# A change to a kernel

A Trainium2 kernel in raw Bass. Each change is traced through the code before it is run; then its result is given, and at the end why.

## The inputs

The reference program's inputs, by name, type and shape:

~~~text
x: float32 [128, 32, 512]
cond_128: float32 [128, 128]
fside_S_0: float32 [32]
L0_cond_W0: float32 [128, 128]
L0_cond_b0: float32 [128]
L0_cond_W1: float32 [128, 128]
L0_cond_b1: float32 [128]
L0_cond_W2: float32 [128, 8]
L0_cond_b2: float32 [8]
L0_cond_weight: float32 [8, 32, 32, 1]
L0_cond_bias_k: float32 [8, 32]
L0_ffn_A: float32 [4, 16, 512]
L0_ffn_B: float32 [4, 512, 16]
L0_ffn_Wr: float32 [4, 512]
L1_cond_weight: float32 [32, 8, 9]
L1_cond_c_weight: float32 [32, 128]
L1_ffn_w_gate: float32 [1376, 512]
L1_ffn_w_up: float32 [1376, 512]
L1_ffn_w_down: float32 [512, 1376]
~~~

## The kernel

This version passes the check below. Parts that the changes do not touch are left out, as marked.

~~~python
from contextlib import ExitStack
import numpy as np
import concourse.bass as bass
from concourse import mybir
ALU = mybir.AluOpType
ACT = mybir.ActivationFunctionType
AX = mybir.AxisListType
F32 = mybir.dt.float32
F16 = mybir.dt.float16
I32 = mybir.dt.int32
U16 = mybir.dt.uint16
RMAX = bass.bass_isa.ReduceOp.max
ds = bass.ds
P = 128
BATCH, CHAN, H = 128, 32, 512
TOK = BATCH * CHAN
TILES = TOK // P
BPT = P // CHAN
GT = 8
GROUPS = TILES // GT
SUP = 4
KTAP, PAD = 9, 4
KUP = 64.0
KT = H // P
EXP_N, TOPK, RANK, MIX_K = 4, 2, 16, 8
ER = EXP_N * RANK
AWN = ER + EXP_N
SCALE = 16.0 / 4.0
INNER = 1376
MT = -(-INNER // P)
INNER_P = MT * P
LAST = INNER - (MT - 1) * P
NC = 512
CHUNKS = TOK // NC
HALF = TOK // 2
BLK = 32
# ... lines 37 to 41 left out
WUP = 1024.0
VDN = 1.0 / 16.0
SIG_ONE = 65536.0
def constants():
# ... lines 46 to 50 left out
    before = np.broadcast_to((j < e).astype(np.float32).reshape(1, -1), (P, EXP_N * EXP_N))
    after = np.broadcast_to((j > e).astype(np.float32).reshape(1, -1), (P, EXP_N * EXP_N))
# ... lines 53 to 59 left out
def pick1(ap, i):
    if isinstance(i, int):
        return ap[:, i]
    one = ap[:, ds(i, 1)]
    return one.rearrange("p a b -> p (a b)") if len(one.shape) == 3 else one.rearrange("p a b c -> p (a b) c")
class Chain:
    def __init__(self, eng, sem):
        self.eng, self.sem, self.base, self.n = eng, sem, 0, 0
# ... lines 68 to 73 left out
    def then(self, ins):
        self(ins)
        self.settle()
# ... lines 77 to 79 left out
    def iteration(self, start, i, per):
        self.base, self.n = start + i * per, 0
    def end(self, start, count, per):
        assert self.n == per, (self.n, per)
        self.base, self.n = start + count * per, 0
def build(nc, a, out):
    with ExitStack() as ctx:
# ... lines 87 to 92 left out
        KB = 1024
        WT = 8 * INNER_P * 2
        O_A, O_B, O_WG, O_WU = 0, 64 * KB, 128 * KB, 128 * KB + WT
# ... lines 96 to 109 left out
        wgT = at(O_WG, [8, INNER_P], F16)
        wuT = at(O_WU, [8, INNER_P], F16)
        wdT = view(wd_region, 0, [MT, 2, H], F16)
        wdT8 = view(wd_region, 0, [MT, 8, P], F16)
        xT = at(O_B, [8, TOK], F16)
# ... lines 115 to 180 left out
        prep_a, prep_b = prep_buffers(wd_region, 0), prep_buffers(arena, O_A + 48 * KB)
# ... lines 182 to 186 left out
        gbuf = at(O_A, [2, TOK], F32)
        ubuf = at(O_A, [2, TOK], F32)
# ... lines 189 to 192 left out
        nv = at(O_WG, [2, HALF], F32)
# ... lines 194 to 221 left out
        gS = sb("gS", [P, MT], F32)
        uS = sb("uS", [P, MT], F32)
# ... lines 224 to 233 left out
        vm = sb("vm", [P, 4], F32)
        vmq = sb("vmq", [P, 2], U16)
        st2 = sb("st2", [P, 2], F32)
        ident = cst[:, C_ID:C_ID + P]
        bank = [ctx.enter_context(nc.psum_tensor(f"bank{i}", [P, 512], F32)) for i in range(8)]
        X, G, S, U, O = range(5)
        SC, INV, ZP, NSC, NINV = 0, 1, 2, 3, 4
        def par(which, col):
            return rg[:, which, col:col + 1]
# ... lines 243 to 273 left out
        s_x1o = sem("x1_stored")
        s_cv = sem("conv_done")
        s_cve = sem("conv_evacuated")
# ... lines 277 to 288 left out
        s_par = sem("range_known")
        s_vm = sem("largest_gate")
        s_vma = sem("largest_gate_act")
        xq_q = sem("x_quantised")
        xq_v = sem("x_integer")
        xq_hi = sem("x_high")
        xq_lo = sem("x_low")
        xq_t = sem("x_turned")
        xq_ed = sem("x_turned_copied_dve")
        xq_ea = sem("x_turned_copied_act")
        g_mm = sem("gate_mm")
        g_ev = sem("gate_evacuated")
        g_st = [sem(f"gate_stored{i}") for i in range(2)]
        g_rd = sem("gate_reduced")
        u_mm = sem("up_mm")
        u_ev = sem("up_evacuated")
        u_st = [sem(f"up_stored{i}") for i in range(2)]
        u_rd = sem("up_reduced")
# ... lines 307 to 311 left out
        s_pr = sem("gated_ready")
        s_pst = [sem(f"gated_stored{i}") for i in range(2)]
# ... lines 314 to 323 left out
        s_dmm = sem("down_mm")
        s_dev = sem("down_evacuated")
        s_x1i = [sem(f"x1_loaded{i}") for i in range(2)]
        s_out = [sem(f"out_stored{i}") for i in range(2)]
        N_SMALL = 15
        N_SLOT = ((MT + 1) // 2, MT // 2)
# ... lines 330 to 335 stand in the diff
            eng.sem_inc(s_none, 1)
        block = ctx.enter_context(nc.Block())
        @block.sync
        def _(sp):
            def small(dst, src):
                sp.dma_start(dst, src).then_inc(s_load, 16)
# ... lines 342 to 364 left out
            with sp.Fori(0, GROUPS - 1) as g:
                sp.wait_ge(s_y0, (g + 1) * GT)
                sp.dma_start(xin, x_v[:, ds((g + 1) * GT, GT), :]).then_inc(s_xin, 16)
                sp.wait_ge(s_x1, (g + 1) * GT + 2)
                sp.dma_start(rows[:, ds(g * GT, GT), :], xres).then_inc(s_x1o, 16)
                sp.wait_ge(s_lo0, g * 2 + 2)
                sp.wait_ge(s_x1o, g * 16 + 16)
                sp.dma_start(xres, x_v[:, ds((g + 1) * GT, GT), :]).then_inc(s_xres, 16)
                for s in range(2):
                    settle_wait(sp, (wn_used[s], g + 2))
                    sp.dma_start(wn[:, s], wg_v[ds(g * 2 * P + (2 + s) * P, P), :]).then_inc(wn_in[s], 16)
            sp.wait_ge(s_x1, GROUPS * GT + 2)
            sp.dma_start(rows[:, (GROUPS - 1) * GT:, :], xres).then_inc(s_x1o, 16)
# ... lines 378 to 384 left out
            sp.wait_ge(xq_q, CHUNKS)
            for s in range(2):
                sp.sem_inc(g_st[s], 16)
            def load_units(m):
                settle_wait(sp, (wn_used[0], m + U0 + 1))
                sp.dma_start(wn[:, 0], wu_v[ds(m * P, P), :]).then_inc(wn_in[0], 16)
                settle_wait(sp, (wn_used[1], m + U1 + 1))
                sp.dma_start(wn3[:, 1], wd_v[:, :, ds(m * P, P)]).then_inc(wn_in[1], 16)
            def load_last_units():
                sp.wait_ge(wn_used[0], MT - 1 + U0 + 1)
                sp.dma_start(wn[0:LAST, 0], wu_v[(MT - 1) * P:INNER, :]).then_inc(wn_in[0], 16)
                sp.wait_ge(wn_used[1], MT - 1 + U1 + 1)
                sp.dma_start(wn3[:, 1, :, 0:LAST], wd_v[:, :, (MT - 1) * P:INNER]).then_inc(wn_in[1], 16)
            gd_v, ud_v, sd_v, od_v = (t.rearrange("m p t -> p m t") for t in (gd, ud, sd, od))
            def store_gate(m, slot):
# ... lines 400 to 438 stand in the diff
            sp.wait_ge(s_pst[1], 16 + 16 * MT)
            sp.wait_ge(u_rd, 2 + MT)
            sp.sem_inc(s_pos[0], 16)
            sp.sem_inc(s_pos[1], 16)
            def load_factors(m, half):
                sp.dma_start(pin[:, half], pick1(sd_v, m)[:, half * HALF:(half + 1) * HALF])\
                    .then_inc(s_pin[half], 16)
                sp.dma_start(uin[:, half], pick1(ud_v, m)[:, half * HALF:(half + 1) * HALF])\
# ... lines 447 to 464 left out
            def load_chunk(c, slot):
                src = od_v[:, :, c * NC:(c + 1) * NC] if isinstance(c, int) else od_v[:, :, ds(c * NC, NC)]
                sp.dma_start(pd[:, slot].rearrange("p (m t) -> p m t", m=MT), src).then_inc(s_din[slot], 16)
# ... lines 468 to 476 left out
            sp.wait_ge(s_par, 5)
            sp.sem_inc(s_out[0], 16)
            sp.sem_inc(s_out[1], 16)
# ... lines 480 to 490 left out
            for s in range(2):
                sp.wait_ge(s_out[s], 16 + 16 * (CHUNKS // 2))
        @block.vector
        def _(dve):
# ... lines 495 to 501 left out
            ch(V.memset(wbd.rearrange("p a b c -> p (a b c)"), 0.0))
            ch(V.memset(st2[:, :], -3.0e38))
            V.memset(ones[:, :], 1.0).then_inc(s_zero, 1)
            ch.settle()
            dve.sem_inc(s_zero, 1)
            for s in range(2):
# ... lines 508 to 514 stand in the diff
            dve.sem_inc(s_sq, 1)
            dve.sem_inc(s_v2, 4)
            dve.sem_inc(s_dv, 1)
            dve.sem_inc(s_dev, 4)
            dve.wait_ge(s_load, 16 * N_SMALL)
            V.tensor_copy(id16[:, :], ident).then_inc(s_ev, 1)
# ... lines 521 to 523 left out
            V.tensor_copy(awT.rearrange("p a b -> p (a b)"), bank[1][:, 0:KT * AWN]).then_inc(s_ev, 1)
# ... lines 525 to 531 left out
            V.tensor_reduce(smx[:, 0:1], bank[7][:, 0:MIX_K], AX.X, ALU.max, negate=True).then_inc(s_ev, 1)
# ... lines 533 to 549 left out
            def power_of_two(dst, src):
                V_i = src.bitcast(I32)
                ch.then(V.tensor_scalar(dst.bitcast(I32), V_i, 0x7F800000, None, ALU.bitwise_and))
            dve.wait_ge(s_wdn, 16)
            ch.then(V.tensor_reduce(dR[:, :], wdnat, AX.X, ALU.max, apply_absolute_value=True))
            ch.then(V.tensor_scalar(dR[:, :], dR[:, :], 1.0 / WMAX, TINY, ALU.mult, ALU.max))
            power_of_two(dS[:, :], dR[:, :])
# ... lines 557 to 563 stand in the diff
                blocks = [NB, BLK]
                def b(v):
                    return v.unsqueeze(2).broadcast_to([P] + blocks)
                dve.wait_ge(wn_in[slot], (u + 1) * 16)
                ch.then(V.tensor_reduce(wsc[:, 0], w.rearrange("p (b k) -> p b k", k=BLK), AX.X, ALU.max,
                                        apply_absolute_value=True))
                ch.then(V.tensor_scalar(wsc[:, 1], wsc[:, 0], 1.0 / WMAX, TINY, ALU.mult, ALU.max))
                ch.then(V.reciprocal(wsc[:, 2], wsc[:, 1]))
                last = V.tensor_tensor(wi.rearrange("p (b k) -> p b k", k=BLK),
                                       w.rearrange("p (b k) -> p b k", k=BLK), b(wsc[:, 2]), ALU.mult)
                if clear:
                    ch.then(last)
                    pad = wn[LAST:P, 0] if slot == 0 else wn[:, 1].rearrange("p (t i) -> p t i", t=KT)[:, :, LAST:P]
                    last = V.memset(pad, 0.0)
                last.then_inc(wn_used[slot], 1)
                dve.wait_ge(wn_used[slot], u + 2)
                ch(V.tensor_scalar(wi, wi, MAGIC, MAGIC, ALU.add, ALU.subtract))
# ... lines 581 to 587 stand in the diff
                    ch.then(V.tensor_tensor(wsc[:, 3].rearrange("p (t b) -> p t b", t=KT),
                                            wsc[:, 1].rearrange("p (t b) -> p t b", t=KT),
                                            dR[:, :].unsqueeze(2).broadcast_to([P, KT, NB // KT]), ALU.mult))
                ch.then(V.tensor_tensor(wi.rearrange("p (b k) -> p b k", k=BLK),
                                        wi.rearrange("p (b k) -> p b k", k=BLK), b(wsc[:, 3]), ALU.mult))
                dve.wait_ge(hl_turned[slot], u + 1)
                ch.then(V.tensor_copy(wsp[:, slot, 0:H], wi))
                V.tensor_tensor(wsp[:, slot, H:2 * H], wi, wsp[:, slot, 0:H], ALU.subtract)\
                    .then_inc(hl_ready[slot], 1)
            dve.wait_ge(s_wk, 16 * 16)
            for half in range(2):
                for j in range(BPT):
                    r = slice(CHAN * j, CHAN * (j + 1))
                    src = wk[r].rearrange("p o k -> p k o")
# ... lines 602 to 618 left out
            Z_STEPS, G_STEPS = 2, 12
# ... lines 620 to 649 left out
            def add_delta(g):
# ... lines 651 to 654 left out
                for s in range(2):
                    settle_wait(dve, (s_hi0, g * 2 + s + 1))
                    ts = slice(s * SUP, (s + 1) * SUP)
                    V.tensor_tensor(xl0[:, ts, PAD:PAD + H], xres[:, ts], xh0[:, ts, PAD:PAD + H], ALU.subtract)\
                        .then_inc(s_lo0, 1)
            def y_range(g, s):
                dve.wait_ge(s_cve, g * GT + s * SUP + SUP + 2)
                at_ = g * GT + s * SUP
                v = y1[:, at_:at_ + SUP] if isinstance(g, int) else y1[:, ds(at_, SUP)]
                col = slice(g * 2 + s, g * 2 + s + 1) if isinstance(g, int) else ds(g * 2 + s, 1)
# ... lines 665 to 671 left out
            PER = Z_STEPS + G_STEPS + 4 + 2 * PREP_G
# ... lines 673 to 687 left out
            def known_range(which, n, k=None):
# ... lines 689 to 693 left out
                dve.sem_inc(s_st, 1)
# ... lines 695 to 706 left out
                ch.then(V.tensor_scalar(par(which, ZP), par(which, ZP), MAGIC, None, ALU.subtract))
                if k is not None:
                    ch.then(V.tensor_scalar(par(which, INV), par(which, INV), k, None, ALU.mult))
                ch.then(V.tensor_scalar(par(which, NSC), par(which, SC), -1.0, None, ALU.mult))
                ch.then(V.tensor_scalar(par(which, NINV), par(which, INV), -1.0, None, ALU.mult))
            known_range(X, 2 * GROUPS)
            dve.sem_inc(s_par, 1)
            ch.then(V.tensor_scalar(gS[:, :], gS[:, :], par(X, SC), 1.0 / (WUP * VDN), ALU.mult, ALU.mult))
# ... lines 715 to 769 stand in the diff
            V.tensor_scalar(vm[:, 0:1], vmq[:, 0:1], -1.0, par(G, ZP), ALU.mult, ALU.add).then_inc(s_vm, 1)
            dve.wait_ge(s_vma, 2)
            ch.then(V.tensor_scalar(vmq[:, 1:2], vm[:, 1:2], SIG_ONE, None, ALU.mult))
            ch.then(V.tensor_tensor(vm[:, 2:3], vm[:, 0:1], vmq[:, 1:2], ALU.mult))
            ch.then(V.tensor_scalar(st[:, S, 0:1], vm[:, 2:3], -1.0, None, ALU.mult))
            def gated(m, half):
                n = m * 2 + half
                dve.wait_ge(s_gq, n + 1)
                dve.wait_ge(s_pst[half], m * 16 + 16)
                V.tensor_scalar(nv[:, half], gq, -1.0, par(G, ZP), ALU.mult, ALU.add).then_inc(s_nv, 1)
                dve.wait_ge(s_sig, n + 1)
                V.tensor_scalar(sq, sig, SIG_ONE, None, ALU.mult).then_inc(s_sq, 1)
# ... lines 782 to 798 stand in the diff
            known_range(S, 0, k=vm[:, 3:4])
            dve.wait_ge(u_rd, 2 + MT)
            known_range(U, MT)
            dve.sem_inc(s_par, 2)
            def product(m, half):
                n = m * 2 + half
                dve.wait_ge(s_q2, n * 2 + 1)
                V.tensor_scalar(vg, qg[:, half], par(S, ZP), None, ALU.subtract).then_inc(s_v2, 1)
                dve.wait_ge(s_q2, n * 2 + 2)
                V.tensor_scalar(vu, qu[:, half], par(U, ZP), None, ALU.subtract).then_inc(s_v2, 1)
                settle_wait(dve, (s_v2, n * 2 + 2 + 4), (s_pos[half], m * 16 + 16))
                col = slice(n, n + 1) if isinstance(n, int) else ds(n, 1)
                V.tensor_tensor_reduce(prod[:, half], vg, vu, 1.0, st2[:, 1:2], ALU.mult, ALU.max,
                                       st2[:, 1:2]).then_inc(s_po, 1)
                dve.wait_ge(s_po, n + 1)
                ch(V.tensor_reduce(st_lo[:, col], prod[:, half], AX.X, ALU.min))
# ... lines 815 to 824 left out
            dve.sem_inc(s_par, 1)
            def d_integer(c, s):
                dve.wait_ge(s_dq, c + 1)
                dve.wait_ge(s_dhi, c + 1)
                V.tensor_scalar(vd, qd, par(O, ZP), VDN, ALU.subtract, ALU.mult).then_inc(s_dv, 1)
# ... lines 830 to 839 left out
            def d_room(pair, s):
                dve.wait_ge(s_x1i[s], pair * 16 + 16)
                dve.wait_ge(s_out[s], pair * 16 + 16)
            dve.wait_ge(s_par, 5)
            d_integer(0, 0)
            for t in range(KT):
                ch.then(V.tensor_scalar(dgS[:, :], ident, dS[:, t:t + 1], None, ALU.mult))
                dve.sem_inc(s_dg, 1)
# ... lines 848 to 856 left out
            for s in range(2):
                d_room((CHUNKS - 2) // 2, s)
                d_out(CHUNKS - 2 + s, s)
        @block.scalar
        def _(act):
            A = nc.scalar
            act.wait_ge(s_zero, 2)
            for j in range(BPT):
                for g in range(4):
                    r = 8 * g
# ... lines 867 to 873 stand in the diff
            act.sem_inc(u_ev, 4)
            act.sem_inc(s_dhi, 1)
            for s in range(2):
                act.sem_inc(wt_copied[s], 1)
            act.wait_ge(s_pe, PE_AT["h1"])
            A.activation(h1T, bank[5][:, 0:P], ACT.Gelu, bias=b01[:, 0:1]).then_inc(s_act, 1)
            act.wait_ge(s_pe, PE_AT["h2"])
            A.activation(h2T, bank[6][:, 0:P], ACT.Gelu, bias=b01[:, 1:2]).then_inc(s_act, 1)
# ... lines 882 to 884 left out
            def copy_weights(u, slot, dst):
                settle_wait(act, (hl_turned[slot], u + 2))
                A.activation(dst, bank[4 + slot][:, :].bitcast(F16).rearrange("p (a b) -> p a b", a=8), ACT.Copy)\
                    .then_inc(wt_copied[slot], 1)
            def y0_out(g):
                for t in range(GT):
# ... lines 891 to 893 left out
                    A.activation(y0T[:, t % 2], bank[t % 2][:, :], ACT.Copy).then_inc(s_y0e, 1)
            def gates_exp(g):
                act.wait_ge(s_d4, g + 1)
                A.activation(gate_t[:, 5, 0:GT * EXP_N], gate_t[:, 4, 0:GT * EXP_N], ACT.Exp).then_inc(s_exp, 1)
            def gmid_out(g):
                for h in range(2):
                    act.wait_ge(s_gt, g * 2 + h + 1)
                    A.activation(gmidT[0:ER, h * SUP:(h + 1) * SUP].rearrange("p a b -> p (a b)"),
                                 bank[4 + h][0:ER, :], ACT.Copy).then_inc(s_gte, 1)
            def x1_high(g):
                for s in range(2):
                    act.wait_ge(s_x1, g * GT + s * SUP + SUP + 2)
                    ts = slice(s * SUP, (s + 1) * SUP)
                    A.activation(xh0[:, ts, PAD:PAD + H], xres[:, ts], ACT.Copy).then_inc(s_hi0, 1)
            def conv_out(g, t):
                settle_wait(act, (s_cv, g * GT + t + 1))
                tile = g * GT + t
                bias = ctxcol[:, tile:tile + 1] if isinstance(g, int) else ctxcol[:, ds(tile, 1)]
                A.activation(pick1(y1, tile), bank[t % 2][:, :], ACT.Identity, bias=bias, scale=1.0 / KUP)\
                    .then_inc(s_cve, 1)
# ... lines 914 to 932 left out
            def x_quant(c):
                settle_wait(act, (xq_v, c + 1))
                v = y1[:, c * SUP:(c + 1) * SUP] if isinstance(c, int) else y1[:, ds(c * SUP, SUP)]
                A.activation(xq, v.rearrange("p a b -> p (a b)"), ACT.Identity, bias=par(X, ZP), scale=par(X, INV))\
                    .then_inc(xq_q, 1)
            def x_high(c, s):
                act.wait_ge(xq_v, c + 2)
# ... lines 940 to 991 stand in the diff
                act.wait_ge(s_nv, n + 1)
                A.activation(gq, graw[:, half], ACT.Identity, bias=par(G, ZP), scale=par(G, INV)).then_inc(s_gq, 1)
            def gate_sigmoid(m, half):
                n = m * 2 + half
                act.wait_ge(s_nv, n + 2)
                act.wait_ge(s_sq, n + 1)
                A.activation(sig, nv[:, half], ACT.Sigmoid, scale=par(G, NSC)).then_inc(s_sig, 1)
# ... lines 999 to 1015 stand in the diff
                    act.wait_ge(s_pin[half], m * 32 + 32)
                    act.wait_ge(s_v2, m * 4 + half * 2 + 2)
                    A.activation(qg[:, half], pin[:, half], ACT.Identity, bias=par(S, ZP), scale=par(S, NINV))\
                        .then_inc(s_q2, 1)
                    A.activation(qu[:, half], uin[:, half], ACT.Identity, bias=par(U, ZP), scale=par(U, INV))\
                        .then_inc(s_q2, 1)
            act.wait_ge(s_par, 5)
            with act.Fori(0, CHUNKS // 2) as i:
                for s in range(2):
# ... lines 1025 to 1027 left out
                    A.activation(qd, pd[:, s], ACT.Identity, bias=par(O, ZP), scale=par(O, INV)).then_inc(s_dq, 1)
                    act.wait_ge(s_dv, c + 2)
                    act.wait_ge(s_dmm, c * SUP + SUP)
                    A.activation(hd[:, s, 0:CH], vd, ACT.Copy).then_inc(s_dhi, 1)
        @block.gpsimd
        def _(pool):
            G_ = nc.gpsimd
            pc = Chain(pool, pch)
            def load(dst, src, signal):
                pool.dma_start(dst, src).then_inc(signal, 16)
# ... lines 1038 to 1075 left out
        def _(pe):
            T = nc.tensor
            for s in range(2):
                pe.sem_inc(hl_turned[s], 1)
            pe.sem_inc(xq_t, 2 * SUP)
            pe.sem_inc(s_dmm, 2 * SUP)
# ... lines 1082 to 1086 left out
            T.transpose(bank[0][:, 0:P], cond, ident).then_inc(s_pe, 1)
            for t in range(KT):
                last = T.transpose(bank[1][:, t * AWN:(t + 1) * AWN], aw[0:AWN, t * P:(t + 1) * P],
                                   cst[0:AWN, C_ID:C_ID + AWN])
            last.then_inc(s_pe, 1)
            for t in range(4):
                last = T.transpose(bank[2][0:ER, t * P:(t + 1) * P], bnat[:, t], ident)
            last.then_inc(s_pe, 1)
            for t in range(2):
                last = T.transpose(bank[3][:, t * P:(t + 1) * P], mixnat[:, t], ident)
            last.then_inc(s_pe, 1)
            T.transpose(bank[4][:, 0:CHAN], cw[0:CHAN, :], cst[0:CHAN, C_ID:C_ID + CHAN]).then_inc(s_pe, 1)
            pe.wait_ge(s_ev, EV_AT["condT"])
            T.matmul(bank[5][:, 0:P], w0, condT, start=True, stop=True).then_inc(s_pe, 1)
# ... lines 1101 to 1109 left out
            for b in range(BPT):
                last = T.matmul(bank[1][CHAN * b:CHAN * (b + 1), 0:TILES], biask[0:MIX_K, :], attT_v[:, b],
                                start=True, stop=True)
            last.then_inc(s_pe, 1)
            condT_v = condT.rearrange("d (t b) -> d b t", b=BPT)
            for b in range(BPT):
                last = T.matmul(bank[2][CHAN * b:CHAN * (b + 1), 0:TILES], cwT, condT_v[:, b], start=True, stop=True)
            last.then_inc(s_pe, 1)
# ... lines 1118 to 1120 left out
            for t in range(KT):
                last = T.matmul(bank[4][:, 0:AWN], ones[:, :], awT[:, t], start=(t == 0), stop=(t == KT - 1))
            last.then_inc(s_pe, 1)
            def turn(wsp, u, slot):
                pe.wait_ge(hl_ready[slot], u + 1)
                pe.wait_ge(wt_copied[slot], u + 1)
                for b in range(8):
                    last = T.transpose(b16(4 + slot)[:, b * P:(b + 1) * P], wsp[:, slot, b * P:(b + 1) * P], id16[:, :])
                last.then_inc(hl_turned[slot], 1)
            pe.wait_ge(s_ev, EV_AT["sumaw"])
            def y0(g, t):
                pe.wait_ge(s_y0e, g * GT + t + 1)
                for k in range(KT):
                    last = T.matmul(bank[t % 2][:, k * P:(k + 1) * P], xin[:, t, k * P:(k + 1) * P], mixbd[:, t],
                                    start=True, stop=True)
                last.then_inc(s_y0, 1)
            def z(g, t):
                pe.wait_ge(s_y0e, g * GT + t + 3)
                for k in range(KT):
                    last = T.matmul(bank[2 + t // SUP][:, (t % SUP) * AWN:(t % SUP + 1) * AWN],
                                    y0T[:, t % 2, k * P:(k + 1) * P], awT[:, k], start=(k == 0), stop=(k == KT - 1))
                last.then_inc(s_z1, 1)
            def mixed(g):
                pe.wait_ge(s_bd, g * BPT + BPT)
                pe.wait_ge(s_xin, g * 16 + 16)
                if not isinstance(g, int):
                    pe.wait_ge(s_cve, (g - 1) * GT + 2)
# ... lines 1148 to 1153 left out
            def delta(g):
                settle_wait(pe, (s_gm, g + 1), (wt_copied[0], g + 1), (wt_copied[1], g + 1))
                for h in range(2):
                    for t in range(SUP):
                        last = T.transpose(bank[4 + h][0:ER, t * P:(t + 1) * P], gmid[:, h * SUP + t], ident)
                    last.then_inc(s_gt, 1)
# ... lines 1160 to 1165 left out
            def convolve(g, t):
                if t % SUP == 0:
                    pe.wait_ge(s_lo0, g * 2 + t // SUP + 1)
                pe.wait_ge(s_cve, g * GT + t + 1)
                n = 0
                for k in range(KTAP):
                    for wh, half in ((0, xh0), (0, xl0), (1, xh0)):
                        last = T.matmul(bank[t % 2][:, :], wbd[:, wh, k], half[:, t, k:k + H], start=(n == 0),
                                        stop=(n == 3 * KTAP - 1))
                        n += 1
                last.then_inc(s_cv, 1)
            mixed(0)
            pe.wait_ge(s_wbd, BPT)
            with pe.Fori(0, GROUPS - 1) as g:
# ... lines 1180 to 1184 left out
                for s in range(2):
                    turn(prep_a[2], g, s)
            delta(GROUPS - 1)
            for t in range(GT):
                convolve(GROUPS - 1, t)
                m = TURN_AFTER.get(t)
                if m is not None:
                    turn(prep_a[2], m // 2, m % 2)
# ... lines 1193 to 1235 stand in the diff
                    .then_inc(s_row, 1)
            def down(c, s):
                pe.wait_ge(s_dlo, c + 1)
                for t in range(SUP):
                    pe.wait_ge(s_dev, c * SUP + t + 1)
                    n = 0
                    for m in range(MT):
                        for vh, wh in ((0, 0), (0, 1), (1, 0)):
                            o_ = vh * CH + m * NC + t * P
                            last = T.matmul(bank[t][:, :], hd[:, s, o_:o_ + P], wdT[:, m, wh], start=(n == 0),
                                            stop=(n == 3 * MT - 1))
                            n += 1
                    last.then_inc(s_dmm, 1)
            pe.wait_ge(u_ev, MT * CHUNKS + 4)
# ... lines 1250 to 1268 left out
~~~

## The check

Each version is built for the chip and then run in the instruction-level simulator with its race detector on. The run must end, and the outputs must be finite and agree with the reference within bounds. A version can fail by a data race, a semaphore race, a deadlock, NaN or inf, wrong values, a read of memory that it has not written, or a refusal by the build. The simulator fills memory that was never written with NaN and refuses most reads of bytes that still belong to an earlier tile.

## Change 1, to the kernel above

~~~diff
--- before.py
+++ after.py
@@ -330,6 +330,8 @@
         U0, U1 = N_SLOT
         TURN_AFTER = {t: 2 * (GROUPS - 1) + k for k, t in enumerate((2, 3, 5, 6, 7))}
         assert max(TURN_AFTER.values()) == MT - 1
+        UNIT_AFTER = {5: 0, 7: 1}
+        LAST_UNIT_AFTER = {2: 0, 4: 1}
         def settle_wait(eng, *waits):
             for s, v in waits:
                 eng.wait_ge(s, v)
@@ -400,39 +402,47 @@
                 sp.wait_ge(g_ev, (m + 1) * CHUNKS + 4)
                 sp.dma_start(pick1(gd_v, m), gbuf[:, slot]).then_inc(g_st[slot], 16)
             load_units(0)
+            store_gate(0, 0)
             with sp.Fori(0, (MT - 3) // 2) as i:
                 for s in range(2):
                     load_units(i * 2 + s + 1)
-                    store_gate(i * 2 + s, s)
+                    store_gate(i * 2 + s + 1, 1 - s)
             load_units(MT - 2)
-            store_gate(MT - 3, 0)
+            store_gate(MT - 2, 1)
             load_last_units()
-            store_gate(MT - 2, 1)
             store_gate(MT - 1, 0)
             def load_gate(m, half):
                 sp.wait_ge(s_gq, m * 2 + half - 1)
                 sp.dma_start(graw[:, half], pick1(gd_v, m)[:, half * HALF:(half + 1) * HALF])\
                     .then_inc(s_gin[half], 16)
+            def store_gated(m, half):
+                settle_wait(sp, (s_pr, m * 2 + half + 1))
+                sp.dma_start(pick1(sd_v, m)[:, half * HALF:(half + 1) * HALF], nv[:, half]).then_inc(s_pst[half], 16)
             def store_up(m, slot):
                 sp.wait_ge(u_ev, (m + 1) * CHUNKS + 4)
-                sp.dma_start(pick1(ud_v, m), ubuf[:, slot]).then_inc(u_st[slot], 16)
-                for half in range(2):
-                    sp.wait_ge(s_pr, m * 2 + half + 1)
-                    sp.dma_start(pick1(sd_v, m)[:, half * HALF:(half + 1) * HALF], nv[:, half])\
-                        .then_inc(s_pst[half], 16)
-            for s in range(2):
+                sp.dma_start(pick1(ud_v, m), ubuf[:, 1 - slot]).then_inc(u_st[slot], 16)
+            def up_step(m, slot, last=False):
+                load_gate(m, 1)
+                store_gated(m - 1, 1)
+                if not last:
+                    load_gate(m + 1, 0)
+                store_gated(m, 0)
+                store_up(m, slot)
+            for s in (1, 0):
                 sp.wait_ge(g_st[s], 16 + 16 * N_SLOT[s])
-                sp.sem_inc(u_st[s], 16)
-            sp.sem_inc(s_pst[0], 16)
-            sp.sem_inc(s_pst[1], 16)
+                sp.sem_inc(u_st[1 - s], 16)
+                sp.sem_inc(s_pst[s], 16)
             for half in range(2):
                 sp.dma_start(graw[:, half], gd_v[:, 0, half * HALF:(half + 1) * HALF]).then_inc(s_gin[half], 16)
-            with sp.Fori(0, (MT - 1) // 2) as i:
-                for s in range(2):
-                    for half in range(2):
-                        load_gate(i * 2 + s + 1, half)
-                    store_up(i * 2 + s, s)
-            store_up(MT - 1, 0)
+            load_gate(1, 0)
+            store_gated(0, 0)
+            store_up(0, 0)
+            with sp.Fori(0, (MT - 3) // 2) as i:
+                for s in range(2):
+                    up_step(i * 2 + s + 1, 1 - s)
+            up_step(MT - 2, 1)
+            up_step(MT - 1, 0, last=True)
+            store_gated(MT - 1, 1)
             for s in range(2):
                 sp.wait_ge(u_st[s], 16 + 16 * N_SLOT[s])
             sp.wait_ge(s_pst[0], 16 + 16 * MT)
@@ -508,7 +518,7 @@
                 dve.sem_inc(wn_used[s], 1)
             dve.sem_inc(s_x1, 2)
             dve.sem_inc(xq_v, 1)
-            dve.sem_inc(xq_ed, 2)
+            dve.sem_inc(xq_ed, 3)
             dve.sem_inc(g_rd, 2)
             dve.sem_inc(u_rd, 2)
             dve.sem_inc(s_nv, 1)
@@ -557,7 +567,7 @@
             ch.then(V.reciprocal(dR[:, :], dS[:, :]))
             ch.then(V.tensor_scalar(dR[:, :], dR[:, :], WUP, None, ALU.mult))
             PREP_G, PREP_D = 11, 7
-            def prep(buffers, u, slot, norm, clear=False):
+            def prep(buffers, u, slot, norm, clear=False, factor=None):
                 wn, wint, wsp, wsc = buffers
                 w = wn[:, slot]
                 wi = wint[:, slot]
@@ -581,7 +591,10 @@
                 if norm is not None:
                     ch.then(V.tensor_reduce(wsc[:, 4, 0:1], wsc[:, 1], AX.X, ALU.max))
                     power_of_two(wsc[:, 4, 1:2], wsc[:, 4, 0:1])
-                    ch(V.tensor_scalar(norm, wsc[:, 4, 1:2], 1.0, None, ALU.mult))
+                    if factor is None:
+                        ch(V.tensor_scalar(norm, wsc[:, 4, 1:2], 1.0, None, ALU.mult))
+                    else:
+                        ch(V.tensor_scalar(norm, wsc[:, 4, 1:2], factor, 1.0 / (WUP * VDN), ALU.mult, ALU.mult))
                     ch.then(V.reciprocal(rS[:, slot], wsc[:, 4, 1:2]))
                     ch.then(V.tensor_scalar(wsc[:, 3], wsc[:, 1], rS[:, slot], WUP, ALU.mult, ALU.mult))
                 else:
@@ -715,55 +728,58 @@
             def x_integer(c, s):
                 dve.wait_ge(xq_q, c + 1)
                 dve.wait_ge(xq_hi, c + 1)
+                if not (isinstance(c, int) and c < 2):
+                    dve.wait_ge(xq_lo, c - 1)
                 V.tensor_scalar(xv[:, s], xq, par(X, ZP), VDN, ALU.subtract, ALU.mult).then_inc(xq_v, 1)
             def x_low(c, s):
                 dve.wait_ge(xq_hi, c + 3)
                 dve.wait_ge(xq_t, c * SUP + SUP)
                 V.tensor_tensor(xhl[:, s, 1], xv[:, s], xhl[:, s, 0], ALU.subtract).then_inc(xq_lo, 1)
-            def x_copy(eng, c, ts, copied):
-                for t in ts:
-                    eng.wait_ge(xq_t, c * SUP + t + 1 + 2 * SUP)
+            def x_copy(c):
+                for t in range(3):
+                    dve.wait_ge(xq_t, c * SUP + t + 1 + 2 * SUP)
                     tile = c * SUP + t
                     dst = xT[:, :, tile * P:(tile + 1) * P] if isinstance(c, int) else xT[:, :, ds(tile * P, P)]
                     src = bank[4 + t][:, :].bitcast(F16).rearrange("p (a b) -> p a b", a=8)
-                    if eng is dve:
-                        V.tensor_copy(dst, src).then_inc(copied, 1)
-                    else:
-                        nc.scalar.activation(dst, src, ACT.Copy).then_inc(copied, 1)
+                    V.tensor_copy(dst, src).then_inc(xq_ed, 1)
             dve.wait_ge(s_x1o, 16 * GROUPS)
             dve.wait_ge(s_par, 1)
             x_integer(0, 0)
+            x_low(0, 0)
+            x_integer(1, 1)
             with dve.Fori(0, (CHUNKS - 2) // 2) as i:
                 for s in range(2):
-                    c = i * 2 + s
-                    x_low(c, s)
-                    x_integer(c + 1, 1 - s)
-                    x_copy(dve, c, (0, 1), xq_ed)
-            x_low(CHUNKS - 2, 0)
-            x_integer(CHUNKS - 1, 1)
-            x_copy(dve, CHUNKS - 2, (0, 1), xq_ed)
+                    c = i * 2 + s + 1
+                    x_low(c, 1 - s)
+                    x_integer(c + 1, s)
+                    x_copy(c - 1)
             x_low(CHUNKS - 1, 1)
-            x_copy(dve, CHUNKS - 1, (0, 1), xq_ed)
+            x_copy(CHUNKS - 2)
+            x_copy(CHUNKS - 1)
             def raw_range(m, buf, slot, ev, rd):
                 dve.wait_ge(ev, m * CHUNKS + CHUNKS + 4)
                 col = slice(m, m + 1) if isinstance(m, int) else ds(m, 1)
                 ch(V.tensor_reduce(st_hi[:, col], buf[:, slot], AX.X, ALU.max))
                 V.tensor_reduce(st_lo[:, col], buf[:, slot], AX.X, ALU.min).then_inc(rd, 1)
-            def gate_step(m, slot, clear=False):
-                prep(prep_b, m + U0, 0, uS[:, m:m + 1] if isinstance(m, int) else uS[:, ds(m, 1)], clear)
+            def units(m, clear=False):
+                prep(prep_b, m + U0, 0, uS[:, m:m + 1] if isinstance(m, int) else uS[:, ds(m, 1)], clear,
+                     factor=par(X, SC))
                 prep(prep_b, m + U1, 1, None, clear)
-                raw_range(m, gbuf, slot, g_ev, g_rd)
+            raw_range(0, gbuf, 0, g_ev, g_rd)
             start = ch.start()
+            PER = 2 * (PREP_G + PREP_D + 1)
             with dve.Fori(0, (MT - 3) // 2) as i:
-                ch.iteration(start, i, 2 * (PREP_G + PREP_D + 1))
-                for s in range(2):
-                    gate_step(i * 2 + s, s)
-            ch.end(start, (MT - 3) // 2, 2 * (PREP_G + PREP_D + 1))
-            gate_step(MT - 3, 0)
-            gate_step(MT - 2, 1, clear=True)
-            gate_step(MT - 1, 0)
+                ch.iteration(start, i, PER)
+                for s in range(2):
+                    units(i * 2 + s)
+                    raw_range(i * 2 + s + 1, gbuf, 1 - s, g_ev, g_rd)
+            ch.end(start, (MT - 3) // 2, PER)
+            units(MT - 3)
+            raw_range(MT - 2, gbuf, 1, g_ev, g_rd)
+            units(MT - 2, clear=True)
+            units(MT - 1)
+            raw_range(MT - 1, gbuf, 0, g_ev, g_rd)
             dve.wait_ge(g_rd, 2 + MT)
-            ch.then(V.tensor_scalar(uS[:, :], uS[:, :], par(X, SC), 1.0 / (WUP * VDN), ALU.mult, ALU.mult))
             known_range(G, MT)
             dve.sem_inc(s_par, 1)
             dve.wait_ge(s_vma, 1)
@@ -782,17 +798,18 @@
                 settle_wait(dve, (s_sq, n + 2))
                 V.tensor_tensor_reduce(nv[:, half], nv[:, half], sq, 1.0, st2[:, 0:1], ALU.mult, ALU.max,
                                        st2[:, 0:1]).then_inc(s_pr, 1)
-            def up_step(m, slot):
-                for half in range(2):
-                    gated(m, half)
-                raw_range(m, ubuf, slot, u_ev, u_rd)
+            gated(0, 0)
+            raw_range(0, ubuf, 1, u_ev, u_rd)
             start = ch.start()
             with dve.Fori(0, (MT - 1) // 2) as i:
                 ch.iteration(start, i, 2)
                 for s in range(2):
-                    up_step(i * 2 + s, s)
+                    m = i * 2 + s + 1
+                    gated(m - 1, 1)
+                    gated(m, 0)
+                    raw_range(m, ubuf, s, u_ev, u_rd)
             ch.end(start, (MT - 1) // 2, 2)
-            up_step(MT - 1, 0)
+            gated(MT - 1, 1)
             dve.wait_ge(s_pr, 2 * MT)
             ch(V.tensor_scalar(st[:, S, 1:2], st2[:, 0:1], 1.0, None, ALU.mult))
             ch.then(V.tensor_scalar(vm[:, 3:4], par(G, SC), 1.0 / SIG_ONE, None, ALU.mult))
@@ -867,7 +884,7 @@
                     act.dma_start(wk[CHAN * j + r:CHAN * j + r + 8, r:r + 8, :],
                                   a["L1_cond_weight"][r:r + 8].rearrange("o i k -> i o k")).then_inc(s_wk, 16)
             act.sem_inc(xq_hi, 2)
-            act.sem_inc(xq_ea, 2)
+            act.sem_inc(xq_ea, 1)
             act.sem_inc(s_y0e, 2)
             act.sem_inc(s_cve, 2)
             act.sem_inc(g_ev, 4)
@@ -940,52 +957,63 @@
                 act.wait_ge(xq_t, c * SUP + SUP)
                 A.activation(xhl[:, s, 0], xv[:, s], ACT.Copy).then_inc(xq_hi, 1)
             def x_copy(c):
-                for t in (2, 3):
-                    settle_wait(act, (xq_t, c * SUP + t + 1 + 2 * SUP))
-                    tile = c * SUP + t
-                    dst = xT[:, :, tile * P:(tile + 1) * P] if isinstance(c, int) else xT[:, :, ds(tile * P, P)]
-                    A.activation(dst, bank[4 + t][:, :].bitcast(F16).rearrange("p (a b) -> p a b", a=8), ACT.Copy)\
-                        .then_inc(xq_ea, 1)
+                settle_wait(act, (xq_t, c * SUP + SUP + 2 * SUP))
+                tile = c * SUP + SUP - 1
+                dst = xT[:, :, tile * P:(tile + 1) * P] if isinstance(c, int) else xT[:, :, ds(tile * P, P)]
+                A.activation(dst, bank[7][:, :].bitcast(F16).rearrange("p (a b) -> p a b", a=8), ACT.Copy)\
+                    .then_inc(xq_ea, 1)
+            def first_gate_out(c, s):
+                settle_wait(act, (g_mm, c + 1))
+                dst = gbuf[:, 0, c * NC:(c + 1) * NC] if isinstance(c, int) else gbuf[:, 0, ds(c * NC, NC)]
+                A.activation(dst, bank[s][:, :], ACT.Copy, scale=gS[:, 0:1]).then_inc(g_ev, 1)
             act.wait_ge(s_par, 1)
-            act.wait_ge(s_x1o, 16 * GROUPS)
             x_quant(0)
-            with act.Fori(0, (CHUNKS - 2) // 2) as i:
-                for s in range(2):
-                    x_high(i * 2 + s, s)
-                    x_quant(i * 2 + s + 1)
-                    x_copy(i * 2 + s)
+            x_high(0, 0)
+            x_quant(1)
+            x_high(1, 1)
+            x_quant(2)
+            x_copy(0)
+            with act.Fori(0, (CHUNKS - 4) // 2) as i:
+                for s in range(2):
+                    c = i * 2 + s + 2
+                    x_high(c, s)
+                    x_quant(c + 1)
+                    x_copy(c - 1)
+                    first_gate_out(c - 2, s)
             x_high(CHUNKS - 2, 0)
             x_quant(CHUNKS - 1)
+            x_copy(CHUNKS - 3)
+            first_gate_out(CHUNKS - 4, 0)
+            x_high(CHUNKS - 1, 1)
             x_copy(CHUNKS - 2)
-            x_high(CHUNKS - 1, 1)
+            first_gate_out(CHUNKS - 3, 1)
             x_copy(CHUNKS - 1)
-            def raw_out(pair, m, slot, c, buf, mm, ev, rd, stored, scale):
+            first_gate_out(CHUNKS - 2, 0)
+            first_gate_out(CHUNKS - 1, 1)
+            def raw_out(pair, m, slot, c, buf, place, mm, ev, rd, stored, scale):
                 if c == 0:
                     act.wait_ge(stored[slot], pair * 16 + 16)
                     act.wait_ge(rd, m + 1)
                 settle_wait(act, (mm, m * CHUNKS + c + 1))
                 col = scale[:, m:m + 1] if isinstance(m, int) else scale[:, ds(m, 1)]
-                A.activation(buf[:, slot, c * NC:(c + 1) * NC], bank[c % 4][:, :], ACT.Copy, scale=col)\
+                A.activation(buf[:, place, c * NC:(c + 1) * NC], bank[c % 4][:, :], ACT.Copy, scale=col)\
                     .then_inc(ev, 1)
+            def copy_unit(m, slot):
+                if slot == 0:
+                    copy_weights(m + U0, 0, wuT[:, :, m * P:(m + 1) * P] if isinstance(m, int) else
+                                 wuT[:, :, ds(m * P, P)])
+                else:
+                    copy_weights(m + U1, 1, wdT8[:, m] if isinstance(m, int) else
+                                 wdT8[:, ds(m, 1)].rearrange("p a b c -> p (a b) c"))
             def gate_step(pair, slot):
                 m = pair * 2 + slot
                 for c in range(CHUNKS):
-                    raw_out(pair, m, slot, c, gbuf, g_mm, g_ev, g_rd, g_st, gS)
-                    if c == 3:
-                        dst = wuT[:, :, m * P:(m + 1) * P] if isinstance(m, int) else wuT[:, :, ds(m * P, P)]
-                        copy_weights(m + U0, 0, dst)
-                    if c == 7:
-                        dst = wdT8[:, m] if isinstance(m, int) else \
-                            wdT8[:, ds(m, 1)].rearrange("p a b c -> p (a b) c")
-                        copy_weights(m + U1, 1, dst)
+                    raw_out(pair, m, slot, c, gbuf, slot, g_mm, g_ev, g_rd, g_st, gS)
+                    if c in UNIT_AFTER:
+                        copy_unit(m - 1, UNIT_AFTER[c])
             with act.Fori(0, (MT - 1) // 2) as i:
-                for s in range(2):
-                    gate_step(i, s)
-            gate_step((MT - 1) // 2, 0)
-            act.wait_ge(s_par, 2)
-            A.activation(vmq[:, 0:1], par(G, 5), ACT.Identity, bias=par(G, ZP), scale=par(G, INV)).then_inc(s_vma, 1)
-            act.wait_ge(s_vm, 1)
-            A.activation(vm[:, 1:2], vm[:, 0:1], ACT.Sigmoid, scale=par(G, NSC)).then_inc(s_vma, 1)
+                gate_step(i, 1)
+                gate_step(i + 1, 0)
             def gate_quant(m, half):
                 n = m * 2 + half
                 act.wait_ge(s_gin[half], m * 16 + 16)
@@ -999,17 +1027,33 @@
             def up_step(pair, slot):
                 m = pair * 2 + slot
                 for c in range(CHUNKS):
-                    raw_out(pair, m, slot, c, ubuf, u_mm, u_ev, u_rd, u_st, uS)
-                    if c == 1 or c == 5:
-                        gate_quant(m, c // 4)
-                    if c == 3 or c == 7:
-                        gate_sigmoid(m, c // 4)
-            for s in range(2):
-                act.wait_ge(g_st[s], 16 + 16 * N_SLOT[s])
+                    raw_out(pair, m, slot, c, ubuf, 1 - slot, u_mm, u_ev, u_rd, u_st, uS)
+                    if isinstance(m, int):
+                        if c in LAST_UNIT_AFTER:
+                            copy_unit(MT - 1, LAST_UNIT_AFTER[c])
+                        if c == 5:
+                            act.wait_ge(s_par, 2)
+                            A.activation(vmq[:, 0:1], par(G, 5), ACT.Identity, bias=par(G, ZP), scale=par(G, INV))\
+                                .then_inc(s_vma, 1)
+                            act.wait_ge(s_vm, 1)
+                            A.activation(vm[:, 1:2], vm[:, 0:1], ACT.Sigmoid, scale=par(G, NSC)).then_inc(s_vma, 1)
+                            for s in range(2):
+                                act.wait_ge(g_st[s], 16 + 16 * N_SLOT[s])
+                    elif c == 1:
+                        gate_quant(m - 1, 1)
+                    elif c == 3:
+                        gate_sigmoid(m - 1, 1)
+                    if c == 5:
+                        gate_quant(m, 0)
+                    if c == 7:
+                        gate_sigmoid(m, 0)
+            act.wait_ge(g_rd, 2 + MT - 1)
+            up_step(0, 0)
             with act.Fori(0, (MT - 1) // 2) as i:
-                for s in range(2):
-                    up_step(i, s)
-            up_step((MT - 1) // 2, 0)
+                up_step(i, 1)
+                up_step(i + 1, 0)
+            gate_quant(MT - 1, 1)
+            gate_sigmoid(MT - 1, 1)
             act.wait_ge(s_par, 4)
             with act.Fori(0, MT) as m:
                 for half in range(2):
@@ -1193,43 +1237,54 @@
             def x_turn(c, s):
                 pe.wait_ge(xq_lo, c + 1)
                 for t in range(SUP):
-                    copied = xq_ed if t < 2 else xq_ea
-                    pe.wait_ge(copied, c * 2 + t % 2 + 1)
+                    if t < 3:
+                        pe.wait_ge(xq_ed, c * 3 + t + 1)
+                    else:
+                        pe.wait_ge(xq_ea, c + 1)
                     for b in range(8):
                         src = xhl[:, s, b // KT, t * H + (b % KT) * P:t * H + (b % KT + 1) * P]
                         last = T.transpose(b16(4 + t)[:, b * P:(b + 1) * P], src, id16[:, :])
                     last.then_inc(xq_t, 1)
             pe.wait_ge(wt_copied[0], U0 + 1)
             pe.wait_ge(wt_copied[1], U1 + 1)
-            with pe.Fori(0, CHUNKS // 2) as i:
-                for s in range(2):
-                    x_turn(i * 2 + s, s)
-            def project(m, w, mm, ev, units):
+            def product(w, m, rhs_of, dst):
+                n = 0
+                for k in range(KT):
+                    for wh, xh in ((0, 0), (0, 1), (1, 0)):
+                        blk = wh * KT + k
+                        lhs = w[:, blk, m * P:(m + 1) * P] if isinstance(m, int) else w[:, blk, ds(m * P, P)]
+                        last = T.matmul(dst, lhs, rhs_of(xh * KT + k), start=(n == 0), stop=(n == 3 * KT - 1))
+                        n += 1
+                return last
+            def first_gate(c, s):
+                settle_wait(pe, (xq_ed, c * 3 + 6), (xq_ea, c + 2), (g_ev, c + 3))
+                product(wgT, 0, lambda b: xT[:, b, c * NC:(c + 1) * NC] if isinstance(c, int) else
+                        xT[:, b, ds(c * NC, NC)], bank[s][:, :]).then_inc(g_mm, 1)
+            pe.wait_ge(s_cve, GROUPS * GT + 2)
+            x_turn(0, 0)
+            with pe.Fori(0, (CHUNKS - 2) // 2) as i:
+                for s in range(2):
+                    x_turn(i * 2 + s + 1, 1 - s)
+                    first_gate(i * 2 + s, s)
+            x_turn(CHUNKS - 1, 1)
+            first_gate(CHUNKS - 2, 0)
+            first_gate(CHUNKS - 1, 1)
+            def project(m, w, mm, ev, unit=None, after=UNIT_AFTER):
                 for c in range(CHUNKS):
-                    pe.wait_ge(xq_ed, c * 2 + 4)
-                    pe.wait_ge(xq_ea, c * 2 + 4)
                     pe.wait_ge(ev, m * CHUNKS + c + 1)
-                    n = 0
-                    for k in range(KT):
-                        for wh, xh in ((0, 0), (0, 1), (1, 0)):
-                            blk = wh * KT + k
-                            lhs = w[:, blk, m * P:(m + 1) * P] if isinstance(m, int) else w[:, blk, ds(m * P, P)]
-                            last = T.matmul(bank[c % 4][:, :], lhs, xT[:, xh * KT + k, c * NC:(c + 1) * NC],
-                                            start=(n == 0), stop=(n == 3 * KT - 1))
-                            n += 1
-                    last.then_inc(mm, 1)
-                    if units and c == 3:
-                        turn(prep_b[2], m + U0, 0)
-                    if units and c == 7:
-                        turn(prep_b[2], m + U1, 1)
-            pe.wait_ge(s_cve, GROUPS * GT + 2)
-            with pe.Fori(0, MT) as m:
-                project(m, wgT, g_mm, g_ev, True)
+                    product(w, m, lambda b: xT[:, b, c * NC:(c + 1) * NC], bank[c % 4][:, :]).then_inc(mm, 1)
+                    if unit is not None and c in after:
+                        slot = after[c]
+                        turn(prep_b[2], unit + (U0, U1)[slot], slot)
+            pe.wait_ge(g_ev, CHUNKS + 4)
+            with pe.Fori(0, MT - 1) as i:
+                project(i + 1, wgT, g_mm, g_ev, i)
+            pe.wait_ge(g_ev, MT * CHUNKS + 4)
+            project(0, wuT, u_mm, u_ev, MT - 1, LAST_UNIT_AFTER)
             pe.wait_ge(wt_copied[0], U0 + MT + 1)
+            with pe.Fori(0, MT - 1) as i:
+                project(i + 1, wuT, u_mm, u_ev)
             pe.wait_ge(wt_copied[1], U1 + MT + 1)
-            pe.wait_ge(g_ev, MT * CHUNKS + 4)
-            with pe.Fori(0, MT) as m:
-                project(m, wuT, u_mm, u_ev, False)
             for t in range(KT):
                 pe.wait_ge(s_dg, t + 1)
                 T.matmul(bank[7][:, t * P:(t + 1) * P], ones[:, :], dgS[:, :], start=True, stop=True)\
~~~

### Trace

1. The diff, in order.
- Constants `UNIT_AFTER`, `LAST_UNIT_AFTER`.
- SP: gate stores shifted, `store_gated` split from `store_up`, up rows placed in `ubuf[:, 1 - slot]`, `u_st` and `s_pst` released one by one.
- DVE: `xq_ed` starts at 3; `prep` gains `factor`; x pipeline reordered with copies of banks 4 to 6; `units` separated from `raw_range`; removed final scaling of `uS`; `gated` shifted by half a row.
- ACT: `xq_ea` starts at 1; wait on `s_x1o` removed; bank 7 copy; `first_gate_out` into `gbuf[:, 0]`; unit copies one row later; the largest-gate work moved into up row 0.
- PE: new `xq_ed`/`xq_ea` counts, `first_gate` on banks 0 and 1, units turned one row later, the last unit in up row 0.

2. Numbers: MT = 11, CHUNKS = 8, SUP = 4, U0 = 6, U1 = 5, `N_SLOT` = (6, 5).

3. DVE x order: int 0, low 0, int 1, then c = 1..6: low c, int c+1, copy c-1; then low 7, copies 6 and 7. `x_integer(2)` overwrites `xv[:, 0]`: `xq_hi` >= 3 is x_high(0) (start 2), and the added `xq_lo` >= 1 is x_low(0). `x_low(2)` needs `xq_t` >= 12, the start of 8 plus turn 0. The slots alternate correctly: c = 1 uses slot 1, integer 2 uses slot 0.

4. ACT order: q0 h0 q1 h1 q2 copy0, then c = 2..5: h, q c+1, copy c-1, out c-2; the tail has h6 q7 copy5 out4 h7 copy6 out5 copy7 out6 out7. Every chunk appears once.

5. Bank reuse in `x_turn`: c = 1, t = 0 waits `xq_ed` >= 4, which is 3 plus copy (0,0). Bank 7 waits `xq_ea` >= 2, which is 1 plus copy 0. `first_gate(c)` waits 3c+6 and c+2: all four copies. Its bank needs `g_ev` >= c+3; out c-2 gives 4+(c-2)+1 = c+3. These agree.

6. Does the three-engine loop stall? PE runs t0, t1, fg0, t2, fg1. t1 needs DVE copy 0 and ACT copy 0, both needing only t0. ACT at c = 2 waits in out 0 for fg0, which needs t1 and the copies of chunk 0; t1 needs low 1, already past. At the end t7 needs ACT copy 6, issued before out 5; fg6 needs `g_ev` >= 9, given by out 4; copy 7 needs only t7. No cycle.

7. Does `first_gate_out` overwrite live data in O_A? Where `y1` lies is left out. `prep_b` at O_A + 48 KB guarded by `xq_q` >= CHUNKS is consistent with `y1` filling the 64 KB. Then slot 0 (16 KB) covers y1 chunks 0 and 1, and out 0 follows q3 on ACT, with `g_mm` depending on the earlier x work. The scale `gS[:, 0:1]` is written by a settled DVE instruction ahead of low 0, so `g_mm` covers it.

8. Removed `act.wait_ge(s_x1o, ...)`: ACT's writes into `xT` wait on `xq_t`, which follows `xq_lo`, which follows DVE's own `s_x1o` wait. Only `x_quant(0)` runs earlier; it writes `xq`. `xq` cannot lie in the `xT` 64 KB, since `xT` is filled while `xq` lives. The placement of `xq` and `xres` is left out, so no conflict is shown, but this is an open edge.

9. Gate rows 1..10. PE waits `g_ev` >= 12, freeing banks 0 and 1 before row 1; afterwards 8m+c+1 matches four banks. ACT row 1 uses slot 1, `g_st[1]` >= 16; row 2 uses slot 0, `g_st[0]` >= 32, met by `store_gate(0, 0)`. SP stores row 1 in slot 1, row 9 in slot 1, row 10 in slot 0. DVE reduces rows 1..8 in the loop, row 9 slot 1, row 10 slot 0. All agree.

10. Units: PE row i+1 turns unit i after chunks 5 and 7; ACT copies after the same chunks. Row 2 chunk 5 needs `units(1)`, behind `raw_range(1)` at `g_ev` >= 20, finished in row 1. `units(10)` slot 0 needs `hl_turned[0]` >= 17, the turn of u = 15 in row 10. Its own turn is in up row 0 chunk 2, slot 1 at chunk 4, matched by `LAST_UNIT_AFTER` on ACT. `clear` still precedes the partial load. `PER` = 2*(11+7+1) = 38, matching two iterations.

11. `uS`: the new factor form gives norm * SC * 1/(WUP*VDN), the same product, with two multiplies as the legal `gS` line has. Did the removed `ch.then` also settle the last max reduction? The remaining wait on `g_rd` >= 13 is for the min reduction behind it; VectorE is strict FIFO, as the Trainium skill's PSUM page states. The same completion is what frees a buffer in `raw_out`, where both reductions read it. The suspicion closes.

12. Up row 0 writes `ubuf[:, 1]`, where gate row 9 lay. `g_rd` >= 12 is 2 plus rows 0..9; `u_st[0]` >= 16 is released after `g_st[1]` >= 96, its five stores. Up row 1 writes place 0, after ACT has passed `s_par` >= 2 (row 10 reduced) and `u_st[1]`, released after `g_st[0]` >= 112. DVE reads place 1 for row 0, 0 for row 1. Row 2 needs `u_rd` >= 3 and `u_st[0]` >= 32. Correct.

13. At ACT chunk 5 of row 0, `s_par` >= 2 needs `units(10)`, row 10's range and the reduction; their PE turns precede chunk 5 and ACT copied both. No cycle. `gq` and `sig` are first written after those turns, so aliasing with `prep_b` would be safe. `graw` loads may now overlap `units(10)`; its address is left out. The old load also ran with no order against the last slot 1 turn, so overlap with that part is unlikely.

14. Gated order is n = 0, then 1, 2, and so on in SP, ACT and DVE. `load_gate(1, 0)` waits `s_gq` >= 1; `gate_quant(0, 1)` waits `s_nv` >= 2, given by n = 0. `gated(1, 0)` needs `s_pst[0]` >= 32 from `store_gated(0, 0)`. SP row 1: load (1,1), store (0,1), load (2,0), store (1,0), store up; each prerequisite lies earlier in ACT. The tail loads (10,1) and stores (10,1); `s_pst` totals 16+16*11. `nv` over `wgT` follows all gate matmuls through `s_gq`.

15. PE up: unit 0 of `wuT` was covered by the `wt_copied` wait of the next turn; later rows wait `wt_copied[0]` >= 18; `wdT` waits 17. Both counts match.

16. The counts agree throughout. The riskiest new access is the `ubuf[:, 1]` write in up row 0, closed by `act.wait_ge(g_rd, 2 + MT - 1)` and the release of `u_st[0]`. The residual risk is a race over hidden placements of `xq` or `graw`. A pass is forecast.

Verdict before the run: it passes the check (chance of passing: 83 in 100).

### Result

The version passed the check.

## Why change 1 passed

A near version failed with a data race:

~~~text
RaceCondition: Single-core race (core 0)
WRITE(sb_arena) without proper synchronization with prior op READ(sb_arena) which is DVE instruction #630, but this WRITE is only synchronized with DVE instructions through #606.
Prior Instruction I-1571 : DVE TensorReduce out=[dt.float32@sb_st_lo_set+10:[[22, 128], [1, 1]]] in=[dt.float32@sb_arena_set:[[44032, 128], [1, 4096]]] op=AluOpType.min axis=AxisListType.X  update:S[gate_reduced]++1
Current Instruction I-2721 : ACT Activation out=[dt.float32@sb_arena_set:[[44032, 128], [1, 512]]] in=[dt.float32@bank0_set:[[512, 128], [1, 512]], 0, dt.float32@sb_uS_set:[[11, 128], [1, 1]], 0] func=ActivationFunctionType.Copy  update:S[up_evacuated]++1
~~~

From that version to this one (the hunks that bear on the fault; 2 others are left out):

~~~diff
--- before.py
+++ after.py
@@ -421,5 +421,5 @@
             def store_up(m, slot):
                 sp.wait_ge(u_ev, (m + 1) * CHUNKS + 4)
-                sp.dma_start(pick1(ud_v, m), ubuf[:, slot]).then_inc(u_st[slot], 16)
+                sp.dma_start(pick1(ud_v, m), ubuf[:, 1 - slot]).then_inc(u_st[slot], 16)
             def up_step(m, slot, last=False):
                 load_gate(m, 1)
@@ -429,7 +429,7 @@
                 store_gated(m, 0)
                 store_up(m, slot)
-            for s in range(2):
+            for s in (1, 0):
                 sp.wait_ge(g_st[s], 16 + 16 * N_SLOT[s])
-                sp.sem_inc(u_st[s], 16)
+                sp.sem_inc(u_st[1 - s], 16)
                 sp.sem_inc(s_pst[s], 16)
             for half in range(2):
@@ -800,5 +800,5 @@
                                        st2[:, 0:1]).then_inc(s_pr, 1)
             gated(0, 0)
-            raw_range(0, ubuf, 0, u_ev, u_rd)
+            raw_range(0, ubuf, 1, u_ev, u_rd)
             start = ch.start()
             with dve.Fori(0, (MT - 1) // 2) as i:
@@ -808,5 +808,5 @@
                     gated(m - 1, 1)
                     gated(m, 0)
-                    raw_range(m, ubuf, 1 - s, u_ev, u_rd)
+                    raw_range(m, ubuf, s, u_ev, u_rd)
             ch.end(start, (MT - 1) // 2, 2)
             gated(MT - 1, 1)
@@ -997,5 +997,5 @@
                 settle_wait(act, (mm, m * CHUNKS + c + 1))
                 col = scale[:, m:m + 1] if isinstance(m, int) else scale[:, ds(m, 1)]
-                A.activation(buf[:, slot, c * NC:(c + 1) * NC], bank[c % 4][:, :], ACT.Copy, scale=col)\
+                A.activation(buf[:, place, c * NC:(c + 1) * NC], bank[c % 4][:, :], ACT.Copy, scale=col)\
                     .then_inc(ev, 1)
             def copy_unit(m, slot):
@@ -1028,5 +1028,5 @@
                 m = pair * 2 + slot
                 for c in range(CHUNKS):
-                    raw_out(pair, m, slot, c, ubuf, u_mm, u_ev, u_rd, u_st, uS)
+                    raw_out(pair, m, slot, c, ubuf, 1 - slot, u_mm, u_ev, u_rd, u_st, uS)
                     if isinstance(m, int):
                         if c in LAST_UNIT_AFTER:
@@ -1048,4 +1048,5 @@
                     if c == 7:
                         gate_sigmoid(m, 0)
+            act.wait_ge(g_rd, 2 + MT - 1)
             up_step(0, 0)
             with act.Fori(0, (MT - 1) // 2) as i:
~~~

The tightest place is the hand-over of O_A from gate rows to up rows. Gate rows alternate slots, so row 9 lies in slot 1 and row 10 in slot 0. Up row 0 can start before DVE has reduced row 10, because ACT's `s_par` wait of 2 now stands at chunk 5 of that row instead of ahead of it. Its wait on `u_rd` is met by the initial count and says nothing about gate reductions.

In the near version up row 0 went to slot 0. The message shows it: the prior read is the min reduction into `sb_st_lo` + 10, which increments `gate_reduced`. The later write is the ACT copy from `bank0` with scale `sb_uS` at column 0, ordered with DVE only through #606, not #630. Evacuation and the store were awaited, the reduction was not.

Here `1 - slot` puts up row 0 over gate row 9, and `act.wait_ge(g_rd, 2 + MT - 1)` asks for 12, the initial 2 plus rows 0 to 9. `u_st[0]` is released after `g_st[1]` reaches 96. Slot 0 is first rewritten in up row 1, after ACT's `s_par` wait of 2, which DVE raises behind `g_rd` 13; `u_st[1]` follows `g_st[0]` at 112. The deciding rule, that an overwrite must be ordered after every reader, comes from the message; the counts come from the code.

The trace in hindsight. The forecast was right. Step 12 decided it: it paired the placement with `g_rd` 12, with `g_st[1]` at 96 for row 0 and with `s_par` and `g_st[0]` at 112 for row 1. Step 16 named the same access as the riskiest, which is the one the near version broke. Step 7 on the place of `y1`, step 8 on `xq` and step 13 on `graw` rested on left-out lines; the pass settles them for the simulator only. Step 11 took completion order from VectorE's strict FIFO queue, with part of `known_range` left out; the simulator pass does not settle that for a chip, not run.

To carry over. When a row's start is moved ahead of the previous phase's last reduction and both phases share a double buffer, find which slot that last row occupies. Check that the first overwrite of each slot waits for both its store and its reduction, since the new phase's own reduction counter (`u_rd` here) starts already met.
